# Transformer block: self-attention, cross-attention and gated expert feed-forward, with layer norms

A Trainium2 kernel in raw Bass, and a series of changes to it. Each change is traced through the code, then its result is given.

The kernel runs three phases over four token groups: self-attention, cross-attention, and a feed-forward stage whose 32 hidden chunks belong to eight gated experts. Float32 operands are split into a high and a low float32r part, and `three` adds three of the four cross products on PE into the PSUM banks `A0` to `Y1`. ACT makes the high parts and the exponentials, DVE makes maxima, inverses, low parts and residual adds, Pool normalises and splits, and SP moves data by DMA, stacking cross-attention keys and queries into `KS` and `QS`. Each compute engine follows its own in-order slot list; only semaphores order the engines against one another, with many wait values from `nth`, which adds an initial credit to the events counted so far. The drain slots of the last attention group already issue the first `up` products of the expert loop through `UP_AHEAD`.

## The inputs

The reference program's inputs, by name, type and shape:

~~~text
x: float32 [16, 128, 256]
ctx_1024: float32 [16, 128, 256]
mask_1x1xSxS2_bk0: bool [1, 1, 128, 128]
L0_attn_W_Q: float32 [16, 64, 256]
L0_attn_b_Q: float32 [16, 64]
L0_attn_W_K: float32 [16, 64, 256]
L0_attn_b_K: float32 [16, 64]
L0_attn_W_V: float32 [16, 64, 256]
L0_attn_b_V: float32 [16, 64]
L0_attn_W_O: float32 [16, 256, 64]
L0_attn_b_O: float32 [256]
L0_xattn_Wq: float32 [256, 256]
L0_xattn_bq: float32 [256]
L0_xattn_Wk: float32 [256, 256]
L0_xattn_bk: float32 [256]
L0_xattn_Wv: float32 [256, 256]
L0_xattn_bv: float32 [256]
L0_xattn_Wo: float32 [256, 256]
L0_xattn_bo: float32 [256]
L0_ffn_gate_w: float32 [8, 256]
L0_ffn_gate_b: float32 [8]
L0_ffn_rms_w: float32 [8]
L0_ffn_w1: float32 [8, 256, 512]
L0_ffn_b1: float32 [8, 512]
L0_ffn_w2: float32 [8, 512, 256]
L0_ffn_b2: float32 [8, 256]
~~~

## The kernel

This version passes the check below. Parts that the changes do not touch are left out, as marked.

~~~python
from collections import namedtuple
from contextlib import ExitStack
import concourse.bass as bass
from concourse import mybir
F32 = mybir.dt.float32
F32R = mybir.dt.float32r
U8 = mybir.dt.uint8
ALU = mybir.AluOpType
ACT = mybir.ActivationFunctionType
AX = mybir.AxisListType
P = 128
D = 256
KD = D // P
GROUPS = 4
TILES = 4
GT = TILES * P
QUADS = 16
PERIOD = QUADS
HEADS = 16
DH1, DH2 = 64, 16
CHUNKS1 = HEADS * DH1 // P
EXPERTS, HID = 8, 512
MCH = EXPERTS * HID // P
EARLY = 9
PIECE = 512
N1, N2 = 16, 4
LN_EPS = 1e-5
F32_EPS = 1.1920928955078125e-07
MASKED = -2.0 ** 60
# ... lines 30 to 32 left out
NBIAS = BK2 + 2
Count = namedtuple("Count", "credit per")
def nth(count, ph, g, i):
    return count.credit + GROUPS * sum(count.per[:ph]) + g * count.per[ph] + i + 1
SLOT = Count(0, (16, 16, 0))
SLOT_F1 = Count(1, (16, 16, 0))
OUT_F1 = Count(1, (0, 2, 0))
SPLIT = Count(0, (8, 2, 0))
# ... lines 41 to 43 left out
QK = Count(0, (16, 4, 0))
QK_F1 = Count(1, (16, 4, 0))
QK_HI = Count(0, (0, 4, 0))
VJ = Count(0, (16, 2, 0))
VJ_F1 = Count(1, (16, 2, 0))
OPROJ = Count(2, (8, 2, 0))
GRP = Count(0, (1, 1, 1))
GRP_F1 = Count(1, (1, 1, 1))
CTX = Count(0, (0, 1, 0))
MSTEP = Count(0, (0, 0, MCH))
MSTEP_F2 = Count(2, (0, 0, MCH))
MSTEP_F4 = Count(4, (0, 0, MCH))
def xte(ph, g, k):
    return (g if ph == 1 else g + GROUPS if ph == 2 else 0) * KD + k + 1
def xpe(ph, g, i):
    return (g - 1 if ph == 0 else GROUPS - 1) * 4 + i + 1
LNST = Count(0, (TILES, TILES, TILES))
KEYS_IN = 6 * 16
FIRST_PAIRS, LAST_PAIRS, PAIRS = (0, 1), (2, 3), (0, 1, 2, 3)
KQ_FIRST = KEYS_IN + 3 * len(FIRST_PAIRS) * 16
KQ_IN = (3 * len(LAST_PAIRS) * 16, KEYS_IN + 3 * len(PAIRS) * 16)
STAGED = 2 * 16
def keys_staged(r, g):
    return STAGED * (g - (r == 0))
RING = 6
def ring(ph, g, n):
    return (QUADS * (GROUPS * ph + g) + n) % RING
def build(nc, x, ctxT, mask, pieces, gateT, biases, rows, out):
    with ExitStack() as ctx:
        def sb(name, shape, dt):
            return ctx.enter_context(nc.sbuf_tensor(name, shape, dt))
        def bank(name):
            return ctx.enter_context(nc.psum_tensor(name, [P, 512], F32))
        def sem(name):
            return ctx.enter_context(nc.semaphore(name))
        arena = sb("arena", [P, MCH * 2 * PIECE], F32R)
        work = (N1 + N2) * 2 * PIECE
        def piece(i, lo, k, a, b):
            at = i * 2 * PIECE + lo * PIECE + k * 256
            return arena[:, at + a:at + b]
# ... lines 84 to 88 left out
        def halves_of(what, cols):
            return cols.rearrange(f"p (s {what} t) -> p s {what} t", s=2, t=GT)
        CT = [halves_of("k", region(2048)), halves_of("k", region(2048))]
        XA = halves_of("k", region(2048))
        KP = region(2048).rearrange("p (r s c) -> p r s c", r=2, s=2)
        QP = region(2048).rearrange("p (r s c) -> p r s c", r=2, s=2)
        AT = region(2048).rearrange("p (r s c) -> p r s c", r=2, s=2)
        assert work == MCH * 2 * PIECE
        KS = arena[0:96, 4096:12288].rearrange("p (r u h t) -> p r u h t", r=2, u=4, h=2)
        QS = arena[0:96, 12288:16384].rearrange("p (r u t) -> p r u t", r=2, u=4)
        PT = sb("PT", [P, 2, 2, 512], F32R)
        XT = sb("XT", [P, 2, KD, GT], F32R)
        qkv = sb("qkv", [P, 4096], F32)
        V = qkv[:, 0:2048].rearrange("p (r t h c) -> p r t h c", r=2, t=TILES, h=4)
        LT = qkv[0:2 * EXPERTS, 0:GT]
        K = qkv[:, 2048:3072].rearrange("p (r c) -> p r c", r=2)
        Q = qkv[:, 3072:4096].rearrange("p (r c) -> p r c", r=2)
        gate = sb("gate", [P, KD, 2, EXPERTS], F32R)
        probs = sb("probs", [P, RING, 512], F32)
        xs = sb("xs", [P, GROUPS * TILES, D], F32)
        xn = sb("xn", [P, TILES, D], F32)
# ... lines 110 to 138 left out
        stage = nc.dram_tensor("stage", (2, 2, P, GT), F32, kind="Internal").ap()
        A0, A1, S0, S1, T, O, Y0, Y1 = (bank(n) for n in ("A0", "A1", "S0", "S1", "T", "O", "Y0", "Y1"))
        S, Y = (S0, S1), (Y0, Y1)
        H = (A0, A1, S0, S1)
# ... lines 143 to 197 left out
        ln_x = sem("ln_x")
        f1_ps = sem("f1_ps")
        act_done = sem("act_done")
        h_hi = sem("h_hi")
        h_lo = sem("h_lo")
        f2_ps = sem("f2_ps")
        lt_ps = sem("lt_ps")
        lt_copy = sem("lt_copy")
        lg_ps = sem("lg_ps")
        lg_v = sem("lg_v")
        lg_a = sem("lg_a")
        lg_pow = sem("lg_pow")
        lg_exp = sem("lg_exp")
        fin = sem("fin")
# ... lines 212 to 223 left out
        LGV = 12
        XT_AT = 3
        SCORES = (7, 11)
        BOTH = (0, 1)
        SKIP = 4
        QK_OPEN = {4: (0, 1), 7: (2, 3)}
        V_OPEN = {4: (0,), 5: (1,), 7: (2, 3)}
# ... lines 231 to 235 left out
        KEYS_SECOND = {-1: [(0, BOTH)], 0: [], 1: []}
        XT1 = ((3, 4), (2, 3))
        ALL = tuple(range(TILES))
        STATS1 = ({0: ALL}, {-6: ALL[:2], -5: ALL[2:]})
        STATS_PARTED = {-8: ALL[:2], -7: ALL[2:]}
        AGGR_PARTED = -6
        AGGR1 = (0, -4)
        NORM1 = ({1: ALL}, {-1: ALL[:2], 1: ALL[2:]})
        NORM_PARTED = {-5: ALL[:2], -4: ALL[2:]}
        PARTS_AT = -1
        BIAS_AT = ((14, 17), (19, 21), (13, 14))
        RESIDUAL1 = (QUADS + 4, QUADS + 1)
        HALF_AT = {0: 0, 4: 1}
        CROSS = ((0, 1), (0, 0), (1, 0), (1, 1))
        def opening(g):
            return isinstance(g, int) and g == 0
        def parted(ph, g):
            return ph == 0 and not opening(g) or ph == 1 and opening(g)
        def shifted(ph, g):
            return ph == 1 and g > 0 or ph == 2 and opening(g)
        def tokens_t(ph, g):
            if ph == 0:
                return XT if g % 2 else PT
            return XA if ph == 1 and opening(g) else XT
# ... lines 260 to 368 left out
                run(order, does, 1, g, ((1, g - 1), (1, g - 2))[:g],
                    later=((1, g + 1) if g + 1 < GROUPS else (2, 0),))
            run(order, does, 2, 0, ((1, GROUPS - 1), (1, GROUPS - 2)), DRAIN)
        DRAIN = 20
        OPEN = 5
        MIXED = (7, 11)
        FIRST_EXPERTS = ((1, 5), (1, 7), (1, 9), (2, 5), (2, 12), (2, 13), (2, 15))
        FIRST_LOWS = ((1, 6), (1, 9), (1, 10), (2, 9), (2, 13), (2, 14), (2, 16))
        LEAD = len(FIRST_EXPERTS)
        UP_AHEAD = {5: (0,), 8: (1,), 11: (2,), 12: (3,), 14: (4,), 16: (5,)}
        GELU_AHEAD = (0, 1)
        LOW_AHEAD = (0, 1)
        def last_part(ph, g):
            return ph == 2 or ph == 1 and g == GROUPS - 1
        def hid(m):
            return probs[:, ring(1, GROUPS - 1, QUADS - RING + m % 4), :]
        def raw_expert(m):
            return early[m % 3] if m < EARLY else wst[:, m % 4, :]
        def v2(job):
            return V2[:, 2 * job:2 * job + 2, :, :].rearrange(
                "p t u (h c) -> p (t u) h c", h=4)[:, :, 0:4:3, :]
        def bank1(g, i):
            return (A0, A1)[(i + (g == 0)) % 2]
        def v2_raw(g, job):
            return bank1(g, 4 + job)[:, :].rearrange("p (u h c) -> p u h c", h=2, c=DH2)
        def w_order(i):
            return WEIGHTS.index(i) + 1
        def w_piece(j):
            return WEIGHTS[j]
        def weight_ready(eng, j):
            i = WEIGHTS[j]
            if i in BY_DVE:
                eng.wait_ge(w_split, BY_DVE.index(i) + 1)
            else:
                eng.wait_ge(w_low, BY_POOL.index(i) + 1)
        def weight_slots(g, n):
            return {(0, 0): (1,), (0, 1): (0,), (0, 2): (2,), (0, 4): (5, 6), (0, 6): (4, 3),
                    (0, 9): (9,), (0, 10): (10, 8), (0, 12): (7,), (0, 13): (13,),
                    (0, 14): (14,), (1, 0): (12,), (1, 1): (11,), (1, 2): (15,), (1, 4): (16,), (1, 6): (17,), (1, 8): (18,),
                    (1, 10): (19,)}.get((g, n), ())
        WEIGHTS = [i for g in range(2) for n in range(PERIOD) for i in weight_slots(g, n)]
        LOW_BY_DVE = {(0, 1): (1,), (0, 4): (0, 2), (0, 7): (4,), (0, 9): (9,), (0, 11): (8,), (1, 0): (12,), (1, 5): (16,)}
        BY_DVE = [i for slot in LOW_BY_DVE.values() for i in slot]
        BY_POOL = [i for i in WEIGHTS if i not in BY_DVE]
        def bank_qk(ph, g, job):
            if ph == 0:
                return {0: Y0, 1: S1, 3: Y1}.get(job, A0) if opening(g) else A0
            return bank1(g, job)
        def acc_v(g, job):
            if opening(g) and job == 1:
                return O[:, 0:D]
            return A1[:, D:2 * D] if opening(g) and job == 3 else A1[:, 0:D]
        PE_ORDER = (
# ... lines 422 to 436 left out
        ACT_ORDER = (
# ... lines 438 to 450 left out
        DVE_ORDER = (
# ... lines 452 to 460 left out
             ("stats", "stats", (0, 0)), ("aggr", "aggr", (0, 0)), ("norm", "norm", (0, 0)),
             ("xt0", "xt0_out", (0, 0))),
            (("inverse", "cross", (0, 2)), ("out", "cross", (0, 5)), ("probs", "cross", (0, 4)),
             ("max", "cross", (0, 0)), ("qk", "q_out", (0, 0)),
             ("residual", "residual", (3, 6)), ("stats", "stats", (0, 0)), ("aggr", "aggr", (0, 0)),
             ("norm", "norm", (0, -1))),
            (("probs", "odd", (1, 0)), ("out", "odd", (1, 0)), ("out_low", "odd", (1, 0)),
             ("max", "cross", (0, 0)), ("stats", "stats", (0, 0))),
            (("max", "even", (0, 0)), ("qk", "q_out", (0, 0)), ("inverse", "even", (0, 0))),
            (("probs", "odd", (1, 0)), ("max", "even", (0, 0)), ("out", "odd", (1, 0)),
             ("inverse", "even", (0, 0)), ("out_low", "odd", (1, 0)), ("stats", "stats", (0, 0))),
            (("inverse", "odd", (0, 0)), ("qk", "q_out", (0, 0)), ("stats", "stats", (0, 0))))
        POOL_ORDER = (
            (("normalise", "quad", (1, 2)), ("out_hi", "cross", (0, 5)), ("out_low", "cross", (0, 6)),
# ... lines 475 to 488 left out
        def _(sp):
            def tokens(g):
                sp.dma_start(xs[:, TILES * g:TILES * (g + 1), :], x[g]).then_inc(x_in, 16)
            def context(g):
                sp.dma_start(craw[:, :].rearrange("p (k t) -> p k t", k=KD),
                             ctxT[g]).then_inc(c_in, 16)
# ... lines 495 to 505 left out
            def first_experts():
                sp.wait_ge(c_lo, nth(CTX, 1, GROUPS - 1, 0))
                for m in range(3):
                    sp.dma_start(raw_expert(m), pieces[N1 + N2 + m]).then_inc(w_in[m], 16)
            def experts(g):
                for j in range(4):
                    m = 4 * g + j
                    if isinstance(g, int) and m < 3:
                        continue
                    if isinstance(g, int) and m == EARLY:
                        sp.wait_ge(pv_ps, nth(SLOT_F2, 1, GROUPS - 1, QUADS - 1))
                    if not isinstance(g, int) or m >= EARLY:
                        sp.wait_ge(e_split, m - 3)
                    elif m >= 3:
                        sp.wait_ge(e_split, m - 2)
                    sp.dma_start(raw_expert(m) if isinstance(g, int) else wst[:, j, :],
                                 pieces[N1 + N2 + m]).then_inc(w_in[j], 16)
            def stack_free(g, r):
                if opening(g):
                    if r:
                        sp.wait_ge(oproj, nth(OPROJ, 0, GROUPS - 1, CHUNKS1 - 1))
                    else:
                        sp.wait_ge(k_zero, 2)
                        sp.wait_ge(qk_ps, nth(QK, 0, GROUPS - 1, 15))
                else:
                    sp.wait_ge(scores_ps, nth(SLOT, 1, g, 8 * r + 7 - QUADS))
            def stage_keys(g, r):
                sp.wait_ge(qk_lo, nth(QK_F1, 1, g, CROSS.index((r, 1))))
                if g > 0:
                    sp.wait_ge(*((kq_in[1], KQ_IN[1] * g) if r else (kq_first, KQ_FIRST * g)))
                for s in range(2):
                    sp.dma_start(stage[r, s], KP[:, r, s, :].bitcast(F32)).then_inc(k_staged[r], 16)
            def stack_keys(g, r):
                if g == 0 and r == 1:
                    sp.wait_ge(k_zero, 4)
                else:
                    stack_free(g, r)
                sp.wait_ge(k_staged[r], keys_staged(r, g + 1))
                for i, s in enumerate((0, 1, 0)):
                    for h in range(2):
                        sp.dma_start(KS[32 * i + 16 * h:32 * i + 16 * h + 16, r, :, h, :].bitcast(F32),
                                     stage[r, s].rearrange("(u h d) t -> h d u t", h=2, d=DH2)[h]
                                     ).then_inc(kq_in[1] if r else kq_first, 16)
            def queries(g, r, us, i, s):
                sp.wait_ge((qk_hi, qk_lo)[s], nth((QK_HI, QK_F1)[s], 1, g, CROSS.index((r, 0))))
                for u in us:
                    sp.dma_start(QS[32 * i:32 * i + 32, r, u, :].bitcast(F32),
                                 QP[32 * u:32 * u + 32, r, s, :].bitcast(F32)
                                 ).then_inc(kq_first if r == 0 and us == FIRST_PAIRS else kq_in[r], 16)
            def stack_queries(g, r, us, rows=((0, 0), (1, 0), (2, 1))):
                stack_free(g, r)
                for i, s in rows:
                    queries(g, r, us, i, s)
            def first_keys(s):
                sp.wait_ge((qk_hi, qk_lo)[s], nth((QK_HI, QK_F1)[s], 1, 0, 0))
                sp.dma_start(stage[0, s], KP[:, 0, s, :].bitcast(F32)).then_inc(k_first[s], 16)
            def first_stack(i, s):
                sp.wait_ge(k_first[s], 16)
# ... lines 564 to 567 left out
            for g in range(GROUPS):
# ... lines 569 to 585 left out
                else:
                    if g == GROUPS - 1:
                        first_experts()
                    stage_keys(g, 0)
                    stack_keys(g, 0)
                    stack_queries(g, 0, FIRST_PAIRS)
                    stack_queries(g, 0, LAST_PAIRS)
                    stack_queries(g, 1, PAIRS, ((0, 0), (1, 0)))
                    stage_keys(g, 1)
                    stack_queries(g, 1, PAIRS, ((2, 1),))
                    stack_keys(g, 1)
            for g in range(4):
                experts(g)
            with sp.Fori(4, MCH // 4) as g:
                experts(g)
            for g in range(GROUPS):
# ... lines 602 to 606 left out
        def _(pe):
            def three(acc, lhs, rhs, first=True, last=True, shared=False):
                for i, (a, b) in enumerate(((0, 0), (0, 1), (1, 0))):
                    mm = pe.matmul(acc, lhs[a], rhs[b], start=first and i == 0,
                                   stop=last and i == 2, skip_group_check=shared)
                return mm
            def tokens_done(ph, g, k):
                if parted(ph, g):
                    pe.wait_ge(xp_lo, xpe(ph, g, 3))
                else:
                    pe.wait_ge(xt_lo, xte(ph, g, k))
            def bank_free(g, i):
                if g > 0 and i == 0:
# ... lines 620 to 623 left out
                elif g == 0 and i == 1:
                    pe.wait_ge(qk_lo, nth(QK_F1, 0, GROUPS - 1, 15))
                elif g > 0 and i < 3:
                    pe.wait_ge(xt_lo, xte(1, g, i - 1))
                else:
                    pe.wait_ge(qk_lo, nth(QK_F1, 1, g, i - 2))
            def project_qk(ph, g, job, halves):
                if ph == 0:
                    c, is_k = job // 2, (job + 1) % 2
                    i, col, src, bank = 4 * (c // 2) + is_k, (c % 2) * P, tokens_t(ph, g), bank_qk(ph, g, job)
                    if not (opening(g) and job < 4):
                        pe.wait_ge(qk_lo, nth(QK_F1, ph, g, job - 1))
                    if job == 0:
                        if opening(g):
                            keep_busy(5)
                        else:
                            tokens_done(ph, g, KD - 1)
                else:
                    c, is_k = CROSS[job]
                    i, col, src, bank = N1 + is_k, c * P, CT[g % 2] if is_k else tokens_t(1, g), bank1(g, job)
                    if 0 in halves:
                        bank_free(g, job)
                    if is_k:
                        pe.wait_ge(c_lo, nth(CTX, 1, g, 0))
                    else:
                        tokens_done(1, g, halves[-1])
                weight_ready(pe, w_order(i) - 1)
                for k in halves:
                    if ph == 0 and opening(g) and job == 0:
                        tokens_done(ph, g, k)
                    mm = three(bank[:, :], [piece(i, s, k, col, col + P) for s in (0, 1)],
                               [src[:, s, k, :] for s in (0, 1)], k == 0, k == KD - 1)
                if 1 in halves:
                    mm.then_inc(qk_ps, 1)
            def project_v(ph, g, job, halves):
                if ph == 0:
# ... lines 660 to 773 left out
            def transpose_tokens(ph, g, banks, free, halves=range(KD)):
                by_tile = ph == 0 and opening(g)
                if not by_tile:
                    pe.wait_ge(ln_x, nth(GRP, ph, g, 0))
                for k in halves:
                    if free[k]:
                        pe.wait_ge(*free[k])
                    for t in range(TILES):
                        if by_tile and k == 0:
                            if t < TILES - 1:
                                pe.wait_ge(ln_tile, t + 1)
                            else:
                                pe.wait_ge(ln_x, nth(GRP, ph, g, 0))
                        mm = pe.transpose(banks[k][:, t * P:(t + 1) * P], xn[:, t, k * P:(k + 1) * P],
                                          ident[:, :])
                    mm.then_inc(xt_ps, 1)
# ... lines 790 to 798 left out
            def transpose_group(ph, g, k):
# ... lines 800 to 805 left out
                transpose_tokens(ph, g, (A1, A0), free, (k,))
            def keep_busy(count):
                for _ in range(count):
                    pe.matmul(S0[:, :].rearrange("p (u c) -> p u c", u=4), ones[:, :],
                              ones[:, :].unsqueeze(1).to_broadcast([P, 4, P]), start=True, stop=True)
            def sum_b2(ph, g, n):
                if ph == 0 and opening(g) and n == 8:
                    pe.wait_ge(b2_split, 2)
                    for i in range(2):
                        mm = pe.matmul(Y0[:, 0:D], ones[0:EXPERTS, :], b2half[:, i, :], start=i == 0, stop=i == 1)
                    mm.then_inc(b2_ps, 1)
# ... lines 817 to 819 left out
            def up(g, m):
                pe.wait_ge(act_done, nth(MSTEP_F4, 2, g, m - 4))
                if m == 0:
                    pe.wait_ge(xt_lo, xte(2, g, KD - 1))
                pe.wait_ge(e_split, m + 1)
                for k in range(KD):
                    mm = three(H[m % 4][:, :], [arena[:, m * 2 * PIECE + s * PIECE + k * P:
                                                      m * 2 * PIECE + s * PIECE + (k + 1) * P]
                                                for s in (0, 1)],
                               [XT[:, s, k, :] for s in (0, 1)], k == 0, k == KD - 1)
                mm.then_inc(f1_ps, 1)
            def down(g, m):
                pe.wait_ge(h_lo, nth(MSTEP_F4, 2, g, m))
                if m == 0:
                    pe.wait_ge(y_read, nth(GRP_F1, 2, g, -1))
                for t in range(TILES):
                    mm = three(Y[t // 2][:, (t % 2) * D:(t % 2 + 1) * D],
                               [PT[:, m % 2, s, t * P:(t + 1) * P] for s in (0, 1)],
                               [piece(m, s, 1, 0, D) for s in (0, 1)],
                               m == 0 and t % 2 == 0, m == MCH - 1, True)
                    if m == MCH - 1 and t == 1:
                        mm.then_inc(y_half, 1)
                mm.then_inc(f2_ps, 1)
            def logits(g):
                pe.wait_ge(xt_lo, xte(2, g, KD - 1))
                for i, (k, s) in enumerate(((0, 0), (0, 1), (1, 0), (1, 1))):
                    mm = pe.matmul(T[0:2 * EXPERTS, :], gate[:, k, :, :].rearrange("p s e -> p (s e)"),
                                   XT[:, s, k, :], start=i == 0, stop=i == 3)
                mm.then_inc(lt_ps, 1)
            def logits_back(g):
                pe.wait_ge(lt_copy, g + 1)
                pe.sem_inc(pe_gate, 1)
                for t in range(TILES):
                    mm = pe.transpose(T[:, t * 2 * EXPERTS:(t + 1) * 2 * EXPERTS], LT[:, t * P:(t + 1) * P],
                                      ident[0:2 * EXPERTS, 0:2 * EXPERTS])
                mm.then_inc(lg_ps, 1)
            def between_slots(ph, g, n):
                sum_b2(ph, g, n)
                if ph == 2:
                    if n == 16:
                        pe.wait_ge(pt_lo, nth(SLOT_F1, 1, GROUPS - 1, QUADS - 1))
                        logits(0)
                    if n == 18:
                        logits_back(0)
                    for m in UP_AHEAD.get(n, ()):
                        if m in (2, 3):
                            pe.wait_ge(exped, nth(SLOT_F2, 1, GROUPS - 1, QUADS - 4 + m))
                        up(0, m)
            attentions(pe, PE_ORDER, {
                "slot": between_slots,
# ... lines 870 to 872 left out
                "xt0": lambda ph, g: transpose_group(ph, g, 0),
                "xt1": lambda ph, g: transpose_group(ph, g, 1)})
            def experts(g):
                first = isinstance(g, int) and g == 0
                last = isinstance(g, int) and g == GROUPS - 1
                lag = 4 if first else 2
                for m in range(6 if first else 0, MCH + lag):
                    if m == MCH - 1 and not last:
                        transpose_tokens(2, g + 1, (T, O), ((lg_v, g * LGV + 1), None))
                    if m < MCH:
                        up(g, m)
                    if m == 1 and not first:
                        logits(g)
                    if m == 4 and not first:
                        logits_back(g)
                    if m == 6 and first:
                        down(g, 0)
                        down(g, 1)
                    if m >= lag:
                        down(g, m - lag)
            experts(0)
            with pe.Fori(1, GROUPS - 1) as g:
                experts(g)
            experts(GROUPS - 1)
        @block.scalar
        def _(act):
            for t in range(2, TILES):
                act.dma_start(xs[:, t:t + 1, :], x[0][:, t:t + 1, :]).then_inc(x_tile[t], 16)
            act.dma_start(bias[:, :], biases).then_inc(b_in, 16)
            act.dma_start(rowc[:, :], rows[0:1, 0:2 * D + 2 * EXPERTS].to_broadcast(
                [P, 2 * D + 2 * EXPERTS])).then_inc(b_in, 16)
            at = 2 * D + 2 * EXPERTS
            act.dma_start(b2raw[:, :], rows[0:1, at:at + EXPERTS * D].rearrange("o (e d) -> (o e) d", e=EXPERTS)
                          ).then_inc(b2_in, 16)
            act.dma_start(msk[:, :], mask).then_inc(b_in, 16)
            act.dma_start(gst[:, :], gateT).then_inc(b_in, 16)
            def tokens_hi(ph, g, banks, halves=range(KD)):
                for k in halves:
                    act.wait_ge(xt_ps, xte(ph, g, k))
                    act.activation(tokens_t(ph, g)[:, 0, k, :], banks[k][:, :], ACT.Copy).then_inc(xt_hi, 1)
            def part_hi(ph, g, i):
                cols, k = slice(i // 2 * D, i // 2 * D + D), i % 2
                act.wait_ge(xp_ps, xpe(ph, g, i))
                act.wait_ge(v_ps, nth(VJ, 0, g - 1 if ph == 0 else GROUPS - 1, 11 + i))
                if ph == 0 and g >= 2:
                    act.wait_ge(qk_ps, nth(QK, 0, g - 2, 15))
                    act.wait_ge(v_ps, nth(VJ, 0, g - 2, 15))
                act.activation(tokens_t(ph, g)[:, 0, k, cols], A1[:, D:2 * D], ACT.Copy).then_inc(xp_hi, 1)
            def weight_hi(i):
                j = w_order(i) - 1
# ... lines 923 to 964 left out
            def xt_evac(ph, g, k):
                tokens_hi(ph, g, (A1, A0), (k,))
            def normalise(ph, g, tiles):
# ... lines 968 to 972 left out
                else:
                    act.wait_ge(xt_ps, xte(ph, g, -1))
                for t in tiles:
                    last = act.activation(xn[:, t, :], xs[:, g * TILES + t, :], ACT.Identity,
# ... lines 977 to 979 left out
            def exp_probs(ph, g, n):
                act.wait_ge(maxed, nth(SLOT, ph, g, n))
                if not (ph == 0 and opening(g) and n < RING):
                    act.wait_ge(pv_ps, nth(SLOT_F2, ph, g, n - RING))
                for u in range(4):
                    last = act.activation(probs[:, ring(ph, g, n), u * P:(u + 1) * P],
# ... lines 986 to 988 left out
            def probs_copy(ph, g, n):
                act.wait_ge(pt_ps, nth(SLOT_F4, ph, g, n))
                act.activation(probs[:, ring(ph, g, n), :], T[:, :], ACT.Copy).then_inc(pt_lo, 1)
            def bias_sum(ph, g):
                act.wait_ge(b2_ps, 1)
                act.activation(b2sum[:, :], Y0[:, 0:D], ACT.Copy).then_inc(b2_sum, 1)
            def expert_hi(m):
                at = m * 2 * PIECE
                act.wait_ge(w_in[m % 4], 16 * ((N1 + N2 + m) // 4 + 1))
                act.activation(arena[:, at:at + PIECE], raw_expert(m), ACT.Copy).then_inc(e_hi, 1)
            def hidden(g, m):
                act.wait_ge(f1_ps, nth(MSTEP, 2, g, m))
                act.wait_ge(h_lo, nth(MSTEP_F4, 2, g, m - 4))
                if isinstance(g, int) and g == 0 and m < 4:
                    act.wait_ge(pv_ps, nth(SLOT_F2, 1, GROUPS - 1, QUADS - RING + m))
                act.activation(hid(m), H[m % 4][:, :], ACT.Gelu,
                               bias=bias[:, B1 + m:B1 + m + 1]).then_inc(act_done, 1)
            def logits_copy(g):
                act.wait_ge(lt_ps, g + 1)
                act.activation(LT, T[0:2 * EXPERTS, :], ACT.Copy).then_inc(lt_copy, 1)
            def weights(ph, g, n):
                if ph == 2 and n == 17:
                    logits_copy(0)
                if ph == 2 and n == 12:
                    for m in GELU_AHEAD:
                        hidden(0, m)
                if last_part(ph, g) and (ph, n) in FIRST_EXPERTS:
                    m = FIRST_EXPERTS.index((ph, n))
                    if m == 4:
                        act.wait_ge(scores_ps, nth(SLOT, 1, GROUPS - 1, QUADS - 1))
                    expert_hi(m)
                if ph == 0:
                    if opening(g) and n == 15:
                        act.activation(gate[:, :, 0, :], gst[:, :].rearrange("p (k e) -> p k e", k=KD),
                                       ACT.Copy).then_inc(g_hi, 1)
            attentions(act, ACT_ORDER, {
                "exp": exp_probs, "probs": probs_copy, "qk": qk_evac, "v": v_evac,
# ... lines 1026 to 1028 left out
            def experts(g):
                last = isinstance(g, int) and g == GROUPS - 1
                for m in range(MCH):
                    if not (isinstance(g, int) and g == 0 and m in GELU_AHEAD):
                        hidden(g, m)
                    act.wait_ge(act_done, nth(MSTEP_F4, 2, g, m))
                    act.wait_ge(f2_ps, nth(MSTEP_F2, 2, g, m - 2))
                    act.activation(PT[:, m % 2, 0, :], hid(m), ACT.Copy).then_inc(h_hi, 1)
                    if isinstance(g, int) and g == 0 and m + LEAD < MCH:
                        expert_hi(m + LEAD)
                    if m == 2 and not (isinstance(g, int) and g == 0):
                        logits_copy(g)
                    if m == 12:
                        act.wait_ge(lg_v, g * LGV + 8)
                        act.activation(lg[:, 4, :], lg[:, 3, :], ACT.Exp, scale=2.0).then_inc(lg_exp, 1)
                if not last:
                    tokens_hi(2, g + 1, (T, O))
            experts(0)
# ... lines 1047 to 1050 left out
        def _(dve):
            def sub_lo(out_, src, hi, sem_):
                dve.tensor_tensor(out_, src, hi.bitcast(F32), ALU.subtract).then_inc(sem_, 1)
            def ln_stats(ph, g, t):
                tile_ = (g * TILES + t)
# ... lines 1056 to 1058 left out
            def ln_finish(ph, g):
# ... lines 1060 to 1064 left out
                dve.wait_ge(ln_aggr, nth(GRP, ph, g, 0))
                dve.tensor_scalar(ve[:, :], mv[:, :, 1], LN_EPS, None, ALU.add).then_inc(ln_var, 1)
            def ln_apply(ph, g, tiles):
                if tiles[0] == 0:
# ... lines 1069 to 1076 left out
                elif not (ph == 0 and g == 0):
                    dve.wait_ge(xt_ps, xte(0, 0, KD - 1) if ph == 0 else xte(ph, g, -1))
                for t in tiles:
                    tile_ = g * TILES + t
# ... lines 1081 to 1108 left out
            def qk_low(ph, g, job):
                if ph == 0:
                    if job == 1 and opening(g):
                        dve.wait_ge(ready_b, 2)
                    c = job // 2
                    dve.wait_ge(qk_ps, nth(QK, ph, g, job))
                    dve.tensor_scalar(Q[:, c % 2, :], bank_qk(ph, g, job)[:, :], bias[:, BQ1 + c:BQ1 + c + 1],
                                      None, ALU.add).then_inc(qk_lo, 1)
                    return
                (c, is_k), bank = CROSS[job], bank1(g, job)
                dve.wait_ge(qk_hi, nth(QK_HI, ph, g, job))
                to, col = KP if is_k else QP, (BK2 if is_k else BQ2) + c
                dve.scalar_tensor_tensor(to[:, c, 1, :], bank[:, :], bias[:, col:col + 1],
                                         to[:, c, 0, :].bitcast(F32), ALU.add, ALU.subtract).then_inc(qk_lo, 1)
            def constants():
                dve.wait_ge(b_in, 64)
                dve.wait_ge(ready, 2)
                dve.tensor_scalar(dropped[:, :], msk[:, :], 0.0, MASKED, ALU.is_equal, ALU.mult)
                dve.tensor_copy(identr[:, :], ident[:, :]).then_inc(ready_v, 1)
            dve.memset(mhalf[:, :], -0.5).then_inc(ready_v, 1)
            def row_max(ph, g, quad):
# ... lines 1130 to 1134 left out
            def row_inverse(ph, g, n):
                dve.wait_ge(exped, nth(SLOT_F2, ph, g, n))
                dve.reciprocal(rinv[:, n % 4, :], rsum[:, n % 4, :]).then_inc(inverted, 1)
            def probs_copy(ph, g, n):
                dve.wait_ge(pt_ps, nth(SLOT_F4, ph, g, n))
                dve.tensor_copy(probs[:, ring(ph, g, n), :], T[:, :]).then_inc(pt_lo, 1)
            def out_sum(ph, g, n):
                if ph == 0:
                    c = n // 2
                    dve.wait_ge(pv_ps, nth(SLOT_F2, ph, g, n))
                    dve.wait_ge(oproj, nth(OPROJ, ph, g, c - 2))
                    dve.tensor_scalar(AT[:, c % 2, 0, :], O[:, :], bias[:, BV1 + c:BV1 + c + 1],
                                      None, ALU.add).then_inc(o_hi, 1)
                elif g == GROUPS - 1 and n == QUADS - 1:
                    dve.wait_ge(pv_ps, nth(SLOT_F2, ph, g, n))
                    dve.wait_ge(oproj, nth(OPROJ, ph, g, -1))
                    dve.tensor_scalar(AT[:, 1, 0, :], O[:, :], bias[:, BV2 + 1:BV2 + 2], None,
                                      ALU.add).then_inc(o_hi, 1)
                    dve.wait_ge(o_hi, nth(SPLIT, ph, g, 1))
                    dve.scalar_tensor_tensor(AT[:, 1, 1, :], O[:, :], bias[:, BV2 + 1:BV2 + 2],
                                             AT[:, 1, 0, :].bitcast(F32), ALU.add, ALU.subtract
                                             ).then_inc(o_lo, 1)
                elif n % 8 == 7:
                    r = n // 8
                    dve.wait_ge(pv_ps, nth(SLOT_F2, ph, g, n))
                    dve.wait_ge(o_lo, nth(SPLIT_F2, ph, g, r - 2))
                    dve.tensor_scalar(oraw[:, r, :], O[:, :], bias[:, BV2 + r:BV2 + r + 1],
                                      None, ALU.add).then_inc(o_sum, 1)
            def out_low(ph, g, n):
                c = n // 2
                dve.wait_ge(o_hi, nth(SPLIT, ph, g, c))
                dve.scalar_tensor_tensor(AT[:, c % 2, 1, :], O[:, :], bias[:, BV1 + c:BV1 + c + 1],
                                         AT[:, c % 2, 0, :].bitcast(F32), ALU.add, ALU.subtract
                                         ).then_inc(o_lo, 1)
            def add_residual(ph, g, halves):
                dve.wait_ge(oproj, nth(OPROJ, ph, g, OPROJ.per[ph] - 1))
                dve.wait_ge(x_biased, nth(GRP, ph, g, 0))
                for j in halves:
# ... lines 1173 to 1176 left out
                if 1 in halves:
                    last.then_inc(y_read, 1)
            def stats(ph, g, tiles):
                first = ph == 0 and opening(g)
                if ph == 0 and not first:
# ... lines 1182 to 1192 left out
            def xt_low(ph, g, k):
                tokens_lo(ph, g, (A1, A0), (k,))
            def hidden_lo(g, m):
                dve.wait_ge(h_hi, nth(MSTEP, 2, g, m))
                sub_lo(PT[:, m % 2, 1, :], hid(m), PT[:, m % 2, 0, :], h_lo)
# ... lines 1198 to 1202 left out
            def weights(ph, g, n):
                if ph == 2 and n == 15:
                    for m in LOW_AHEAD:
                        hidden_lo(0, m)
                if ph == 0:
                    for i in LOW_BY_DVE.get((g, n), ()):
                        weight_lo(i)
                if ph == 0 and opening(g):
                    if n == 12:
                        constants()
                    if n == 15:
                        dve.wait_ge(g_hi, 1)
                        sub_lo(gate[:, :, 1, :], gst[:, :].rearrange("p (k e) -> p k e", k=KD),
                               gate[:, :, 0, :], g_split)
# ... lines 1217 to 1222 left out
                def after(n):
                    dve.wait_ge(lg_v, g * LGV + n)
                def l3(i):
                    return lg[:, i, :].rearrange("p (t e) -> p t e", t=TILES)
                def row(i):
                    return rowc[:, 2 * D + i * EXPERTS:2 * D + (i + 1) * EXPERTS].unsqueeze(1) \
                        .to_broadcast([P, TILES, EXPERTS])
                def col(i):
                    return gs[:, i, :].unsqueeze(2).to_broadcast([P, TILES, EXPERTS])
# ... lines 1232 to 1302 left out
            def experts(g):
                last = isinstance(g, int) and g == GROUPS - 1
                for m in range(MCH):
                    if not (isinstance(g, int) and g == 0 and m in LOW_AHEAD):
                        hidden_lo(g, m)
                    if isinstance(g, int) and g == 0 and m + LEAD < MCH:
                        if m == 0:
                            dve.wait_ge(e_split, LEAD)
                        expert_lo(m + LEAD)
                    if 4 <= m <= 11:
                        gating(g, m - 4)
                    if 14 <= m <= 18:
                        gating(g, m - 6)
                    if m >= MCH - TILES:
                        gate_bias(g, m - MCH + TILES)
                    if not last:
                        if 20 <= m < 24:
                            if m == 20:
                                dve.wait_ge(y_read, nth(GRP_F1, 1, g + 1, 0))
                                dve.sem_inc(dve_gate, 1)
                            ln_stats(2, g + 1, m - 20)
                        if m == 24:
                            ln_finish(2, g + 1)
                        if m == 26:
                            ln_apply(2, g + 1, range(TILES))
                if not last:
                    tokens_lo(2, g + 1, (T, O))
                finish(g)
# ... lines 1331 to 1335 left out
        def _(pool):
# ... lines 1337 to 1339 left out
            pool.memset(ones[:, :].bitcast(F32), 1.0).then_inc(warm, 1)
            pool.memset(ident[:, :], 0.0).then_inc(ready, 1)
            pool.wait_ge(ready, 1)
            pool.affine_select(out=ident[:, :], in_=ident[:, :], compare_op=ALU.not_equal, fill=1.0,
                               base=0, pattern=[[-1, P]], channel_multiplier=1).then_inc(ready, 1)
            def split_b2():
# ... lines 1346 to 1348 left out
                pool.tensor_tensor(b2half[:, 1, :], b2raw[:, :], b2half[:, 0, :].bitcast(F32),
                                   ALU.subtract).then_inc(b2_split, 1)
            def weight_low(i):
                raw = wst[:, (w_order(i) - 1) % 4, :]
                at = i * 2 * PIECE
                pool.wait_ge(w_hi, w_order(i))
                pool.tensor_tensor(arena[:, at + PIECE:at + 2 * PIECE], raw,
                                   arena[:, at:at + PIECE].bitcast(F32), ALU.subtract).then_inc(w_low, 1)
            def inv_sqrt(ph, g):
                if ph == 0 and isinstance(g, int) and g == 0:
# ... lines 1359 to 1361 left out
            def normalise(ph, g, n):
                pool.wait_ge(inverted, nth(SLOT, ph, g, n))
                p3 = probs[:, ring(ph, g, n), :].rearrange("p (u c) -> p u c", u=4)
                pool.tensor_tensor(p3, p3, rinv[:, n % 4, :].unsqueeze(2).to_broadcast([P, 4, P]),
                                   ALU.mult).then_inc(normed, 1)
            def out_hi(ph, g, n):
                if n % 8 == 7 and (g, n) != (GROUPS - 1, QUADS - 1):
                    r = n // 8
                    pool.wait_ge(o_sum, nth(OUT_F1, ph, g, r))
                    pool.wait_ge(oproj, nth(OPROJ, ph, g, r - 2))
                    pool.sem_inc(pool_gate, 1)
                    pool.tensor_copy(AT[:, r, 0, :], oraw[:, r, :]).then_inc(o_hi, 1)
            def out_low(ph, g, n):
                if n % 8 == 7 and (g, n) != (GROUPS - 1, QUADS - 1):
                    r = n // 8
                    pool.wait_ge(o_hi, nth(SPLIT, ph, g, r))
                    pool.tensor_tensor(AT[:, r, 1, :], oraw[:, r, :], AT[:, r, 0, :].bitcast(F32),
                                       ALU.subtract).then_inc(o_lo, 1)
            def out_bias(ph, g, part):
                if part == 0:
# ... lines 1382 to 1387 left out
                if part == 1:
                    add.then_inc(x_biased, 1)
            def split_context(ph, g, to, part):
                k = part % 2
                raw, hi, lo = (craw[:, k * GT:(k + 1) * GT], CT[to % 2][:, 0, k, :],
                               CT[to % 2][:, 1, k, :])
                if part == 0:
                    pool.wait_ge(c_in, nth(CTX, 1, to, 0) * 16)
                    if to > 1:
                        pool.wait_ge(qk_ps, nth(QK, 1, to - 2, 3))
                        pool.wait_ge(v_ps, nth(VJ, 1, to - 2, 1))
                if part < 2:
# ... lines 1400 to 1408 left out
            def blank_keys(half):
                if half == 0:
                    pool.wait_ge(oproj, nth(OPROJ, 0, GROUPS - 1, 5))
                at = 8192 + 2048 * half
                pool.memset(arena[:, at:at + 2048].bitcast(F32), 0.0).then_inc(k_zero, 1)
# ... lines 1414 to 1449 left out
            def inv_rms(g):
                pool.wait_ge(lg_v, g * LGV + 4)
                pool.tensor_tensor(gs[:, 2, :], gs[:, 1, :], mhalf[:, :], ALU.pow).then_inc(lg_pow, 1)
# ... lines 1453 to 1458 left out
_OUT = (16, 128, 256)
def kernel(**inputs):
# ... lines 1461 to 1464 left out
    def halves(w):
        n = w.shape[1] // 256
        return w.reshape(2, P, n, 256).transpose(2, 1, 0, 3).reshape(n, P, PIECE)
# ... lines 1468 to 1491 left out
    for name, a in (("x", x), ("ctxT", ctxT), ("mask", mask), ("pieces", pieces), ("gateT", gateT),
# ... lines 1493 to 1495 left out
        args.append(nc.dram_tensor("in_" + name, a.shape, mybir.dt.from_np(a.dtype),
                                   kind="ExternalInput").ap())
    args.append(nc.dram_tensor("out_0", (GROUPS, P, TILES, D), F32, kind="ExternalOutput").ap())
# ... lines 1499 to 1502 left out
~~~

## The check

Each version is built for the chip and then run in the instruction-level simulator with its race detector on. The run must end, and the outputs must be finite and agree with the reference within bounds. A version can fail by a data race (a PSUM bank conflict among them), a semaphore race, a deadlock, NaN or inf, wrong values, a read of memory that it has not written, or a refusal by the build. The simulator fills memory that was never written with NaN and refuses most reads of bytes that still belong to an earlier tile.

## Change 1, to the kernel above

This one passes the check and is taken as given; some later changes start from it.

~~~diff
--- before.py
+++ after.py
@@ -372,8 +372,8 @@
         DRAIN = 20
         OPEN = 5
         MIXED = (7, 11)
-        FIRST_EXPERTS = ((1, 5), (1, 7), (1, 9), (2, 5), (2, 12), (2, 13), (2, 15))
-        FIRST_LOWS = ((1, 6), (1, 9), (1, 10), (2, 9), (2, 13), (2, 14), (2, 16))
+        FIRST_EXPERTS = ((1, 5), (1, 7), (1, 9), (2, 5), (2, 12), (2, 13))
+        FIRST_LOWS = ((1, 6), (1, 9), (1, 10), (2, 9), (2, 13), (2, 14))
         LEAD = len(FIRST_EXPERTS)
         UP_AHEAD = {5: (0,), 8: (1,), 11: (2,), 12: (3,), 14: (4,), 16: (5,)}
         GELU_AHEAD = (0, 1)
@@ -403,11 +403,11 @@
                 eng.wait_ge(w_low, BY_POOL.index(i) + 1)
         def weight_slots(g, n):
             return {(0, 0): (1,), (0, 1): (0,), (0, 2): (2,), (0, 4): (5, 6), (0, 6): (4, 3),
-                    (0, 9): (9,), (0, 10): (10, 8), (0, 12): (7,), (0, 13): (13,),
+                    (0, 9): (9,), (0, 10): (10,), (0, 11): (8,), (0, 12): (7,), (0, 13): (13,),
                     (0, 14): (14,), (1, 0): (12,), (1, 1): (11,), (1, 2): (15,), (1, 4): (16,), (1, 6): (17,), (1, 8): (18,),
                     (1, 10): (19,)}.get((g, n), ())
         WEIGHTS = [i for g in range(2) for n in range(PERIOD) for i in weight_slots(g, n)]
-        LOW_BY_DVE = {(0, 1): (1,), (0, 4): (0, 2), (0, 7): (4,), (0, 9): (9,), (0, 11): (8,), (1, 0): (12,), (1, 5): (16,)}
+        LOW_BY_DVE = {(0, 1): (1,), (0, 4): (0, 2), (0, 7): (4,), (0, 12): (8,), (1, 0): (12,), (1, 5): (16,)}
         BY_DVE = [i for slot in LOW_BY_DVE.values() for i in slot]
         BY_POOL = [i for i in WEIGHTS if i not in BY_DVE]
         def bank_qk(ph, g, job):
@@ -464,8 +464,8 @@
              ("max", "cross", (0, 0)), ("qk", "q_out", (0, 0)),
              ("residual", "residual", (3, 6)), ("stats", "stats", (0, 0)), ("aggr", "aggr", (0, 0)),
              ("norm", "norm", (0, -1))),
-            (("probs", "odd", (1, 0)), ("out", "odd", (1, 0)), ("out_low", "odd", (1, 0)),
-             ("max", "cross", (0, 0)), ("stats", "stats", (0, 0))),
+            (("probs", "odd", (1, 0)), ("out", "odd", (1, 0)), ("max", "cross", (0, 0)),
+             ("out_low", "odd", (1, 0)), ("stats", "stats", (0, 0))),
             (("max", "even", (0, 0)), ("qk", "q_out", (0, 0)), ("inverse", "even", (0, 0))),
             (("probs", "odd", (1, 0)), ("max", "even", (0, 0)), ("out", "odd", (1, 0)),
              ("inverse", "even", (0, 0)), ("out_low", "odd", (1, 0)), ("stats", "stats", (0, 0))),
@@ -552,9 +552,9 @@
                     sp.dma_start(QS[32 * i:32 * i + 32, r, u, :].bitcast(F32),
                                  QP[32 * u:32 * u + 32, r, s, :].bitcast(F32)
                                  ).then_inc(kq_first if r == 0 and us == FIRST_PAIRS else kq_in[r], 16)
-            def stack_queries(g, r, us, rows=((0, 0), (1, 0), (2, 1))):
+            def stack_queries(g, r, us):
                 stack_free(g, r)
-                for i, s in rows:
+                for i, s in enumerate((0, 0, 1)):
                     queries(g, r, us, i, s)
             def first_keys(s):
                 sp.wait_ge((qk_hi, qk_lo)[s], nth((QK_HI, QK_F1)[s], 1, 0, 0))
@@ -590,9 +590,8 @@
                     stack_keys(g, 0)
                     stack_queries(g, 0, FIRST_PAIRS)
                     stack_queries(g, 0, LAST_PAIRS)
-                    stack_queries(g, 1, PAIRS, ((0, 0), (1, 0)))
+                    stack_queries(g, 1, PAIRS)
                     stage_keys(g, 1)
-                    stack_queries(g, 1, PAIRS, ((2, 1),))
                     stack_keys(g, 1)
             for g in range(4):
                 experts(g)
@@ -627,6 +626,15 @@
                     pe.wait_ge(xt_lo, xte(1, g, i - 1))
                 else:
                     pe.wait_ge(qk_lo, nth(QK_F1, 1, g, i - 2))
+            def first_keys(bank, w, src):
+                for k in BOTH:
+                    pe.wait_ge(xt_hi, xte(0, 0, k))
+                    for s in (0, 1):
+                        pe.matmul(bank[:, :], w[k][s], src[:, 0, k, :], start=k == s == 0, stop=False)
+                for k in BOTH:
+                    pe.wait_ge(xt_lo, xte(0, 0, k))
+                    mm = pe.matmul(bank[:, :], w[k][0], src[:, 1, k, :], start=False, stop=k == KD - 1)
+                return mm
             def project_qk(ph, g, job, halves):
                 if ph == 0:
                     c, is_k = job // 2, (job + 1) % 2
@@ -635,7 +643,7 @@
                         pe.wait_ge(qk_lo, nth(QK_F1, ph, g, job - 1))
                     if job == 0:
                         if opening(g):
-                            keep_busy(5)
+                            keep_busy(2)
                         else:
                             tokens_done(ph, g, KD - 1)
                 else:
@@ -648,9 +656,11 @@
                     else:
                         tokens_done(1, g, halves[-1])
                 weight_ready(pe, w_order(i) - 1)
+                if ph == 0 and opening(g) and job == 0:
+                    mm = first_keys(bank, [[piece(i, s, k, 0, P) for s in (0, 1)] for k in BOTH], src)
+                    mm.then_inc(qk_ps, 1)
+                    return
                 for k in halves:
-                    if ph == 0 and opening(g) and job == 0:
-                        tokens_done(ph, g, k)
                     mm = three(bank[:, :], [piece(i, s, k, col, col + P) for s in (0, 1)],
                                [src[:, s, k, :] for s in (0, 1)], k == 0, k == KD - 1)
                 if 1 in halves:
~~~

## Change 2, on top of change 1

This one passes the check and is taken as given; a later change starts from it.

~~~diff
--- before.py
+++ after.py
@@ -552,9 +552,9 @@
                     sp.dma_start(QS[32 * i:32 * i + 32, r, u, :].bitcast(F32),
                                  QP[32 * u:32 * u + 32, r, s, :].bitcast(F32)
                                  ).then_inc(kq_first if r == 0 and us == FIRST_PAIRS else kq_in[r], 16)
-            def stack_queries(g, r, us):
+            def stack_queries(g, r, us, rows=((0, 0), (1, 0), (2, 1))):
                 stack_free(g, r)
-                for i, s in enumerate((0, 0, 1)):
+                for i, s in rows:
                     queries(g, r, us, i, s)
             def first_keys(s):
                 sp.wait_ge((qk_hi, qk_lo)[s], nth((QK_HI, QK_F1)[s], 1, 0, 0))
@@ -590,8 +590,9 @@
                     stack_keys(g, 0)
                     stack_queries(g, 0, FIRST_PAIRS)
                     stack_queries(g, 0, LAST_PAIRS)
-                    stack_queries(g, 1, PAIRS)
+                    stack_queries(g, 1, PAIRS, ((0, 0), (1, 0)))
                     stage_keys(g, 1)
+                    stack_queries(g, 1, PAIRS, ((2, 1),))
                     stack_keys(g, 1)
             for g in range(4):
                 experts(g)
@@ -1155,15 +1156,6 @@
                     dve.wait_ge(oproj, nth(OPROJ, ph, g, c - 2))
                     dve.tensor_scalar(AT[:, c % 2, 0, :], O[:, :], bias[:, BV1 + c:BV1 + c + 1],
                                       None, ALU.add).then_inc(o_hi, 1)
-                elif g == GROUPS - 1 and n == QUADS - 1:
-                    dve.wait_ge(pv_ps, nth(SLOT_F2, ph, g, n))
-                    dve.wait_ge(oproj, nth(OPROJ, ph, g, -1))
-                    dve.tensor_scalar(AT[:, 1, 0, :], O[:, :], bias[:, BV2 + 1:BV2 + 2], None,
-                                      ALU.add).then_inc(o_hi, 1)
-                    dve.wait_ge(o_hi, nth(SPLIT, ph, g, 1))
-                    dve.scalar_tensor_tensor(AT[:, 1, 1, :], O[:, :], bias[:, BV2 + 1:BV2 + 2],
-                                             AT[:, 1, 0, :].bitcast(F32), ALU.add, ALU.subtract
-                                             ).then_inc(o_lo, 1)
                 elif n % 8 == 7:
                     r = n // 8
                     dve.wait_ge(pv_ps, nth(SLOT_F2, ph, g, n))
@@ -1375,14 +1367,14 @@
                 pool.tensor_tensor(p3, p3, rinv[:, n % 4, :].unsqueeze(2).to_broadcast([P, 4, P]),
                                    ALU.mult).then_inc(normed, 1)
             def out_hi(ph, g, n):
-                if n % 8 == 7 and (g, n) != (GROUPS - 1, QUADS - 1):
+                if n % 8 == 7:
                     r = n // 8
                     pool.wait_ge(o_sum, nth(OUT_F1, ph, g, r))
                     pool.wait_ge(oproj, nth(OPROJ, ph, g, r - 2))
                     pool.sem_inc(pool_gate, 1)
                     pool.tensor_copy(AT[:, r, 0, :], oraw[:, r, :]).then_inc(o_hi, 1)
             def out_low(ph, g, n):
-                if n % 8 == 7 and (g, n) != (GROUPS - 1, QUADS - 1):
+                if n % 8 == 7:
                     r = n // 8
                     pool.wait_ge(o_hi, nth(SPLIT, ph, g, r))
                     pool.tensor_tensor(AT[:, r, 1, :], oraw[:, r, :], AT[:, r, 0, :].bitcast(F32),
~~~

## Change 3, on top of change 2

~~~diff
--- before.py
+++ after.py
@@ -100,7 +100,6 @@
         XT = sb("XT", [P, 2, KD, GT], F32R)
         qkv = sb("qkv", [P, 4096], F32)
         V = qkv[:, 0:2048].rearrange("p (r t h c) -> p r t h c", r=2, t=TILES, h=4)
-        LT = qkv[0:2 * EXPERTS, 0:GT]
         K = qkv[:, 2048:3072].rearrange("p (r c) -> p r c", r=2)
         Q = qkv[:, 3072:4096].rearrange("p (r c) -> p r c", r=2)
         gate = sb("gate", [P, KD, 2, EXPERTS], F32R)
@@ -201,8 +200,6 @@
         h_hi = sem("h_hi")
         h_lo = sem("h_lo")
         f2_ps = sem("f2_ps")
-        lt_ps = sem("lt_ps")
-        lt_copy = sem("lt_copy")
         lg_ps = sem("lg_ps")
         lg_v = sem("lg_v")
         lg_a = sem("lg_a")
@@ -375,7 +372,7 @@
         FIRST_EXPERTS = ((1, 5), (1, 7), (1, 9), (2, 5), (2, 12), (2, 13))
         FIRST_LOWS = ((1, 6), (1, 9), (1, 10), (2, 9), (2, 13), (2, 14))
         LEAD = len(FIRST_EXPERTS)
-        UP_AHEAD = {5: (0,), 8: (1,), 11: (2,), 12: (3,), 14: (4,), 16: (5,)}
+        UP_AHEAD = {5: (0,), 8: (1,), 11: (2,), 12: (3,), 14: (4,)}
         GELU_AHEAD = (0, 1)
         LOW_AHEAD = (0, 1)
         def last_part(ph, g):
@@ -552,9 +549,9 @@
                     sp.dma_start(QS[32 * i:32 * i + 32, r, u, :].bitcast(F32),
                                  QP[32 * u:32 * u + 32, r, s, :].bitcast(F32)
                                  ).then_inc(kq_first if r == 0 and us == FIRST_PAIRS else kq_in[r], 16)
-            def stack_queries(g, r, us, rows=((0, 0), (1, 0), (2, 1))):
+            def stack_queries(g, r, us):
                 stack_free(g, r)
-                for i, s in rows:
+                for i, s in enumerate((0, 0, 1)):
                     queries(g, r, us, i, s)
             def first_keys(s):
                 sp.wait_ge((qk_hi, qk_lo)[s], nth((QK_HI, QK_F1)[s], 1, 0, 0))
@@ -590,9 +587,8 @@
                     stack_keys(g, 0)
                     stack_queries(g, 0, FIRST_PAIRS)
                     stack_queries(g, 0, LAST_PAIRS)
-                    stack_queries(g, 1, PAIRS, ((0, 0), (1, 0)))
+                    stack_queries(g, 1, PAIRS)
                     stage_keys(g, 1)
-                    stack_queries(g, 1, PAIRS, ((2, 1),))
                     stack_keys(g, 1)
             for g in range(4):
                 experts(g)
@@ -657,11 +653,9 @@
                     else:
                         tokens_done(1, g, halves[-1])
                 weight_ready(pe, w_order(i) - 1)
-                if ph == 0 and opening(g) and job == 0:
-                    mm = first_keys(bank, [[piece(i, s, k, 0, P) for s in (0, 1)] for k in BOTH], src)
-                    mm.then_inc(qk_ps, 1)
-                    return
                 for k in halves:
+                    if ph == 0 and opening(g) and job == 0:
+                        tokens_done(ph, g, k)
                     mm = three(bank[:, :], [piece(i, s, k, col, col + P) for s in (0, 1)],
                                [src[:, s, k, :] for s in (0, 1)], k == 0, k == KD - 1)
                 if 1 in halves:
@@ -853,16 +847,12 @@
                 mm.then_inc(f2_ps, 1)
             def logits(g):
                 pe.wait_ge(xt_lo, xte(2, g, KD - 1))
-                for i, (k, s) in enumerate(((0, 0), (0, 1), (1, 0), (1, 1))):
-                    mm = pe.matmul(T[0:2 * EXPERTS, :], gate[:, k, :, :].rearrange("p s e -> p (s e)"),
-                                   XT[:, s, k, :], start=i == 0, stop=i == 3)
-                mm.then_inc(lt_ps, 1)
-            def logits_back(g):
-                pe.wait_ge(lt_copy, g + 1)
-                pe.sem_inc(pe_gate, 1)
                 for t in range(TILES):
-                    mm = pe.transpose(T[:, t * 2 * EXPERTS:(t + 1) * 2 * EXPERTS], LT[:, t * P:(t + 1) * P],
-                                      ident[0:2 * EXPERTS, 0:2 * EXPERTS])
+                    for i, (k, s) in enumerate(((0, 0), (0, 1), (1, 0), (1, 1))):
+                        mm = pe.matmul(T[:, t * 2 * EXPERTS:(t + 1) * 2 * EXPERTS],
+                                       XT[:, s, k, t * P:(t + 1) * P],
+                                       gate[:, k, :, :].rearrange("p s e -> p (s e)"),
+                                       start=i == 0, stop=i == 3)
                 mm.then_inc(lg_ps, 1)
             def between_slots(ph, g, n):
                 sum_b2(ph, g, n)
@@ -870,8 +860,6 @@
                     if n == 16:
                         pe.wait_ge(pt_lo, nth(SLOT_F1, 1, GROUPS - 1, QUADS - 1))
                         logits(0)
-                    if n == 18:
-                        logits_back(0)
                     for m in UP_AHEAD.get(n, ()):
                         if m in (2, 3):
                             pe.wait_ge(exped, nth(SLOT_F2, 1, GROUPS - 1, QUADS - 4 + m))
@@ -887,18 +875,15 @@
                 first = isinstance(g, int) and g == 0
                 last = isinstance(g, int) and g == GROUPS - 1
                 lag = 4 if first else 2
-                for m in range(6 if first else 0, MCH + lag):
+                for m in range(5 if first else 0, MCH + lag):
                     if m == MCH - 1 and not last:
                         transpose_tokens(2, g + 1, (T, O), ((lg_v, g * LGV + 1), None))
                     if m < MCH:
                         up(g, m)
                     if m == 1 and not first:
                         logits(g)
-                    if m == 4 and not first:
-                        logits_back(g)
-                    if m == 6 and first:
+                    if m == 5 and first:
                         down(g, 0)
-                        down(g, 1)
                     if m >= lag:
                         down(g, m - lag)
             experts(0)
@@ -1014,12 +999,7 @@
                     act.wait_ge(pv_ps, nth(SLOT_F2, 1, GROUPS - 1, QUADS - RING + m))
                 act.activation(hid(m), H[m % 4][:, :], ACT.Gelu,
                                bias=bias[:, B1 + m:B1 + m + 1]).then_inc(act_done, 1)
-            def logits_copy(g):
-                act.wait_ge(lt_ps, g + 1)
-                act.activation(LT, T[0:2 * EXPERTS, :], ACT.Copy).then_inc(lt_copy, 1)
             def weights(ph, g, n):
-                if ph == 2 and n == 17:
-                    logits_copy(0)
                 if ph == 2 and n == 12:
                     for m in GELU_AHEAD:
                         hidden(0, m)
@@ -1047,8 +1027,6 @@
                     act.activation(PT[:, m % 2, 0, :], hid(m), ACT.Copy).then_inc(h_hi, 1)
                     if isinstance(g, int) and g == 0 and m + LEAD < MCH:
                         expert_hi(m + LEAD)
-                    if m == 2 and not (isinstance(g, int) and g == 0):
-                        logits_copy(g)
                     if m == 12:
                         act.wait_ge(lg_v, g * LGV + 8)
                         act.activation(lg[:, 4, :], lg[:, 3, :], ACT.Exp, scale=2.0).then_inc(lg_exp, 1)
~~~

This change computes token-major logits directly into `T`, removing `LT` and its copy and transposes, starts group 0's expert loop at step 5, and restores the single query pass and the per-half first projection. Two things are to be checked: whether the four accumulation groups in bank `T` keep each other's finished sums, and whether group 0 runs `up` and `down` exactly once per `m`, in order.

In the new `logits`, tile `t` writes `T[:, t * 2 * EXPERTS:(t + 1) * 2 * EXPERTS]`, columns 16t to 16t + 15. Its four matmuls run back to back, opened by `start=i == 0`, before the next tile begins. The Trainium skill's PSUM page says that such a start clears the bank's written-bits and no data. No matmul returns to a finished tile, so all four sums stay. The last of the 16 matmuls raises `lg_ps`, once per group: at slot 16 for group 0, at `m == 1` for the others.

`UP_AHEAD` now issues `up` for 0 to 4, and the loop from 5 issues 5 to 31. Step 5 calls `down(g, 0)`, then `down(g, m - lag)`, which is 1; step 35 ends with 31. Each runs once, and the `y_read` wait in `m == 0` comes first. `up(0, 5)` needs `act_done` at 6, the credit of 4 plus two `GELU_AHEAD` steps.

Job 0 awaits `xt_lo` at k + 1 before each half. The low query row awaits `qk_lo` of job 2, below the job 3 that `stage_keys` awaits, so no circle forms.

Verdict: it passes the check.

Result: the version passed the check.

## Change 4, on top of change 1

~~~diff
--- before.py
+++ after.py
@@ -552,9 +552,9 @@
                     sp.dma_start(QS[32 * i:32 * i + 32, r, u, :].bitcast(F32),
                                  QP[32 * u:32 * u + 32, r, s, :].bitcast(F32)
                                  ).then_inc(kq_first if r == 0 and us == FIRST_PAIRS else kq_in[r], 16)
-            def stack_queries(g, r, us):
+            def stack_queries(g, r, us, rows=((0, 0), (1, 0), (2, 1))):
                 stack_free(g, r)
-                for i, s in enumerate((0, 0, 1)):
+                for i, s in rows:
                     queries(g, r, us, i, s)
             def first_keys(s):
                 sp.wait_ge((qk_hi, qk_lo)[s], nth((QK_HI, QK_F1)[s], 1, 0, 0))
@@ -590,8 +590,9 @@
                     stack_keys(g, 0)
                     stack_queries(g, 0, FIRST_PAIRS)
                     stack_queries(g, 0, LAST_PAIRS)
-                    stack_queries(g, 1, PAIRS)
+                    stack_queries(g, 1, PAIRS, ((0, 0), (1, 0)))
                     stage_keys(g, 1)
+                    stack_queries(g, 1, PAIRS, ((2, 1),))
                     stack_keys(g, 1)
             for g in range(4):
                 experts(g)
~~~

This change splits the second-half query copies, issuing the two high rows before `stage_keys(g, 1)` and the low row after it. Two things are to be checked: whether the `kq_in[1]` wait in `stage_keys` proves that the previous group's reads of `stage[1]` have landed despite increments from the current queries, and whether every `QS` row is written only after its old readers finish.

Each group raises `kq_in[1]` by six key copies and twelve query copies, 16 each: 288, which is `KQ_IN[1]`. When `stage_keys(g, 1)` waits for 288g, eight current query copies, worth 128, are already issued, so the number alone could mix groups. Those copies stand behind `stack_free(g, 1)`, which waits for `scores_ps` at `nth(SLOT, 1, g, 8 * r + 7 - QUADS)`, or 64 + 16g: every score of the previous group. The version before the diff passed, so its second-half scores follow the copies into `KS[:, 1]` and `QS[:, 1]` that they read; these copies raise only `kq_in[1]`, and the diff leaves PE alone. All 288g increments are thus in before the first current query, and the reads of `stage[1]` have landed.

The two passes write partitions 0 to 63, then 64 to 95, of `QS[:, 1]`, for four pairs: 8 + 4 copies, still twelve. Each pass calls `stack_free(g, 1)` first, so for g above 0 each follows the old scores; for group 0, whose calls are not printed, `stack_free` awaits `oproj` at 34, the last self-attention projection. The low pass awaits `qk_lo` of job 2, already passed when `stage_keys` awaited job 3.

Verdict: it passes the check.

Result: the version passed the check.

## Change 5, on top of change 4

~~~diff
--- before.py
+++ after.py
@@ -870,8 +870,6 @@
                     if n == 16:
                         pe.wait_ge(pt_lo, nth(SLOT_F1, 1, GROUPS - 1, QUADS - 1))
                         logits(0)
-                    if n == 18:
-                        logits_back(0)
                     for m in UP_AHEAD.get(n, ()):
                         if m in (2, 3):
                             pe.wait_ge(exped, nth(SLOT_F2, 1, GROUPS - 1, QUADS - 4 + m))
@@ -887,7 +885,7 @@
                 first = isinstance(g, int) and g == 0
                 last = isinstance(g, int) and g == GROUPS - 1
                 lag = 4 if first else 2
-                for m in range(6 if first else 0, MCH + lag):
+                for m in range(5 if first else 0, MCH + lag):
                     if m == MCH - 1 and not last:
                         transpose_tokens(2, g + 1, (T, O), ((lg_v, g * LGV + 1), None))
                     if m < MCH:
~~~

This change removes the slot-18 call `logits_back(0)` and lets group 0's expert loop on the tensor engine begin at step 5 rather than 6. Two things are to be checked: whether group 0's logits in `LT` are still transposed into `T` with `lg_ps` raised, and whether each `up` and `down` of group 0 runs once only, given `UP_AHEAD` and the `m == 6` branch.

At slot 17 ACT still runs `logits_copy(0)`, filling `LT` and raising `lt_copy` to 1. The remaining call of `logits_back` stands under `if m == 4 and not first`, so group 0's `LT` is never transposed and `lg_ps` rises only for groups 1 to 3. DVE calls `gating` from `m == 4`, after `hidden_lo(0, 4)`; the matching ACT copy waits for `f2_ps` at 5, three `down` calls past the credit. An earlier fault comes before that.

Slots 5 to 16 in `UP_AHEAD` cover `up` for 0 to 5, and step 5 issues `up(0, 5)` again. The same step satisfies `if m >= lag` with `lag` 4 and issues `down(0, 1)`. The `m == 6` branch issues `down(0, 0)` and `down(0, 1)` one step later.

Only `down` with `m == 0` holds `pe.wait_ge(y_read, nth(GRP_F1, 2, g, -1))`, a wait for 9: one credit and eight residual adds. The early call needs `h_lo` at 6, reached by `hidden_lo(0, 1)` in DVE's slot 15, and nothing printed puts the residual adds ahead of that call in DVE's list. Its matmul for tile 0 writes `Y[0]`, bank `Y0`, unordered against the last cross-attention residual read on DVE.

Verdict: it fails with a data race.

Result: the version failed with a data race.

~~~text
PsumBankConflict: PSUM bank conflict (core 0): PE WRITE(Y0) and the earlier DVE READ(Y0) both use PSUM bank 6, partitions 0-31, and nothing orders them: the earlier instruction is DVE instruction #632 and engine PE is only synchronized with DVE instructions through #631. Two engines may not access one 2048-byte PSUM bank within the same 32-partition quadrant at the same time, reads included and whether or not their bytes overlap (here partitions 0-127 on DVE and 0-127 on PE): the bank is one single-ported RAM per partition and the hardware does not arbitrate. On trn2 the NEFF runs to completion and NRT reports TRAINIUM_NC_ERROR_TYPE_PSUM_COLLISION (NRT_EXEC_COMPLETED_WITH_ERR, code 1004), a colliding read can return corrupted data and a colliding Activation or DVE write is mostly dropped; measured for every pairing of a PE write, an Activation read or write and a DVE read or write in one block, clean across quadrants and across banks. Order the two with a semaphore wait, or put them on different banks. (neuron-cc's scheduler fences such pairs, in a pass concourse does not run; Tile serializes the accesses to each PSUM bank.)
[cut]
~~~
